# A change to a kernel

A Trainium2 kernel in raw Bass for eight cores. Each change is traced through the code before it is run; then its result is given, and at the end why.

## The inputs

From the reference program:

~~~python
kernel_name = 'mk_adaln_d1_jaxref_2048_7e5292'
~~~

The reference program's inputs, by name, type and shape, before any split over the cores:

~~~text
L0_attn_x: float32 [8, 2048, 2048]
L0_attn_Wq: float32 [2048, 2048]
L0_attn_Wk: float32 [2048, 512]
L0_attn_Wv: float32 [2048, 512]
L0_attn_Wo: float32 [2048, 2048]
L0_ffn_gate_w: float32 [2048, 6144]
L0_ffn_up_w: float32 [2048, 6144]
L0_ffn_down_w: float32 [6144, 2048]
L0_ffn_gate_scale: float32 [6144]
L0_ffn_up_scale: float32 [6144]
L0_ffn_down_scale: float32 [2048]
L0_c: float32 [8, 2048]
L0_wmod: float32 [2048, 12288]
~~~

## The kernel

This version passes the check below. Parts that the changes do not touch are left out, as marked.

~~~python
import math
from contextlib import ExitStack
import numpy as np
import concourse.bass as bass
import concourse.mybir as mybir
from concourse.bass_utils import run_bass_kernel_spmd
F32 = mybir.dt.float32
BF16 = mybir.dt.bfloat16
F8 = mybir.dt.float8e4
AF = mybir.ActivationFunctionType
ALU = mybir.AluOpType
AX = mybir.AxisListType
D = 2048
# ... lines 14 to 16 left out
I = 6144
# ... lines 18 to 21 left out
SA, CA, GA_, SB, CB, GB_ = range(6)
# ... lines 23 to 58 left out
def dense_order():
# ... lines 60 to 67 left out
    order += [("wo", t) for t in range(4, 64)]
    return order
ORDER = dense_order()
IDX = {key: i for i, key in enumerate(ORDER)}
# ... lines 72 to 80 stand in the diff
    return (b + 2) % 4
def key_blocks(qc):
    return min(qc + 1, 5)
def build():
    nc = bass.Bass("TRN2", target_bir_lowering=False)
    stack = ExitStack()
    def dram(name, shape, dtype, kind):
        return nc.dram_tensor(name, shape, dtype, kind=kind).ap()
    xin = dram("x", [T, D], F32, "ExternalInput")
    wq = dram("wq", [D, H * HD], F32, "ExternalInput")
    wk = dram("wk", [D, HK * HD], F32, "ExternalInput")
# ... lines 92 to 99 stand in the diff
    ds_p = dram("ds_p", [1, D], F32, "ExternalInput")
    ident = dram("ident", [128, 128], F32, "ExternalInput")
    mask = dram("mask", [128, 2, 128], F32, "ExternalInput")
# ... lines 103 to 108 stand in the diff
        assert off % 32 == 0 and off + size <= LIMIT, (name, off, size)
        return nc.alloc_sbuf_tensor_at(name, shape, dtype, offset=off)
    O_S = BASE
    id_bf = sb("id_bf", [128, 128], BF16, O_S)
# ... lines 113 to 115 left out
    csil = sb("csil", [128, 16], F32, O_S + 1600)
    gsus = sb("gsus", [128, 96], F32, O_S + 1664)
# ... lines 118 to 126 left out
    ones = sb("ones", [128, 128], F32, O_S + 3232)
    csilb = sb("csilb", [128, 16], BF16, O_S + 4288)
    sab = sb("sab", [128, 16], BF16, O_S + 4320)
    gac = sb("gac", [128, 3, 16], F32, O_S + 4352)
    bias = sb("bias", [128, 2, 4], F32, O_S + 4256)
# ... lines 132 to 142 stand in the diff
    k_fm = [sb("k_fm%d" % g, [128, T], BF16, off) for g, off in
# ... lines 144 to 168 stand in the diff
    xs = [sb("xs%d" % i, [128, D], F32, off) for i, off in
          enumerate((O_A + 4096, O_A + 20480, O_H + 49152, O_H + 57344))]
    wq0 = [sb("wq0%d" % i, [128, 8, 512], BF16, O_A + 16384 * i + 4096)
           for i in range(2)]
    xh_at = [O_A + 16384 * (2 + i // 3) + 4096 * (i % 3) for i in range(6)]
    xh_at += [O_A, O_A + 16384]
# ... lines 175 to 185 stand in the diff
    def sem(name):
        return stack.enter_context(nc.semaphore(name))
# ... lines 188 to 191 left out
    d_wa = [sem("d_wa%d" % i) for i in range(4)]
    d_sah = [sem("d_sah%d" % i) for i in range(2)]
# ... lines 194 to 203 stand in the diff
    d_h2 = [sem("d_h2%d" % i) for i in range(2)]
    d_yx = [sem("d_yx%d" % i) for i in range(2)]
    d_y = [sem("d_y%d" % i) for i in range(2)]
# ... lines 207 to 212 left out
    ln_xh = sem("ln_xh")
# ... lines 214 to 216 left out
    l2_mm = sem("l2_mm")
    l2_ev = sem("l2_ev")
# ... lines 219 to 222 left out
    dt_mm = sem("dt_mm")
    dt_fr = [sem("dt_fr%d" % i) for i in range(2)]
# ... lines 225 to 230 left out
    at_av = sem("at_av")
    at_ae = sem("at_ae")
# ... lines 233 to 241 stand in the diff
    gb_ok = sem("gb_ok")
    dn_pc = sem("dn_pc")
    dn_mm = sem("dn_mm")
    dn_ev = sem("dn_ev")
    dn_y = sem("dn_y")
    def slab(w, c0, n=512):
        return w[:, c0:c0 + n].rearrange("(c p) n -> p c n", p=128)
    def done(*tile):
        return IDX[tile] + 1
    def freed(e, *tile):
        t = IDX[tile]
        e.wait_ge(dt_fr[t % 2], t // 2 + 1)
# ... lines 254 to 258 left out
    def x1_landed(e):
        e.wait_ge(d_x1[0], 96)
        e.wait_ge(d_x1[1], 80)
        e.wait_ge(d_x1[2], 80)
    def sync_program(e):
# ... lines 264 to 275 left out
        def store_h2(i):
            e.wait_ge(l2_ev, i + 1)
            i -= 32
            e.dma_start(h2s[:, i // 16, i % 16, :],
                        h2st[:, i % 3, :]).then_inc(d_hs[i % 3], 16)
        e.wait_ge(dt_mm, done("q", 15, 3))
# ... lines 282 to 285 left out
        for w in range(64):
            tc = w // 4
            if w % 4 == 3:
                e.wait_ge(wo_x1, w + 1)
                e.dma_start(x1s[tc * 128:(tc + 1) * 128, :],
                            x1c[tc % 3][:, :]).then_inc(d_x1[tc % 3], 16)
                if 1 <= tc and tc + 2 < 16:
                    e.wait_ge(d_x1[(tc - 1) % 3], 16 * ((tc - 1) // 3 + 1))
                    e.wait_ge(ln_xh, 16 + tc)
                    load_x(tc + 2)
            if w in LN2_WO:
# ... lines 297 to 316 stand in the diff
                s, tok = t // 8, f * 1024 + t % 8 * 128
                if g >= 2:
                    e.wait_ge(dn_y, g - 1)
# ... lines 320 to 325 stand in the diff
                g = 32 * f + t
                s, tok = t // 8, f * 1024 + t % 8 * 128
                e.wait_ge(dn_y, g + 1)
                e.dma_start(yout[tok:tok + 128, s * 512:(s + 1) * 512],
# ... lines 330 to 335 stand in the diff
        e.dma_start(id_bf[:, :], ident).then_inc(d_k, 16)
        e.dma_start(s_mask[:, :, :], mask).then_inc(d_m, 16)
        def load_ca(s):
            e.dma_start(wa[s][:, :, :], slab(wmod, CA * D + s * 512)
                        ).then_inc(d_wa[s], 16)
        def load_sa(i):
            if i < 2:
                e.wait_ge(dt_mm, done("m", CA, 0))
            else:
                e.wait_ge(dt_mm, done("sa", i - 2))
            e.dma_start(sah[:, i % 2, :, :], slab(wmod, SA * D + i * 256, 256)
                        ).then_inc(d_sah[i % 2], 16)
        def load_wb(slot, w, c0):
            e.dma_start(wb[:, slot, :, :], slab(w, c0)).then_inc(d_wb[slot], 16)
# ... lines 350 to 367 left out
        for g in range(1, 4):
            e.tensor_scalar(k_fm[g][:, :], k_fm[g][:, :], bias[:, 1, g:g + 1], None,
                            ALU.add).then_inc(kb_p, 1)
        for i in range(1, 3):
            e.wait_ge(dt_mm, done("m", *MODS[i - 1]))
            load_mod(*MODS[i])
        for i in range(3, 6):
            e.wait_ge(dt_mm, done("m", *MODS[i - 1]))
            load_mod(*MODS[i])
        e.wait_ge(dt_mm, done("m", *MODS[5]))
        load_wb(0, wq, 1024)
        e.wait_ge(dt_mm, done("q", 7, 3))
        load_mod(*MODS[6])
        e.wait_ge(dt_mm, done("m", *MODS[6]))
        load_mod(*MODS[7])
        e.wait_ge(dt_mm, done("m", *MODS[7]))
        load_wb(1, wq, 1536)
        e.wait_ge(dt_mm, done("q", 11, 3))
        load_mod(GA_, 0)
        for s in range(4):
            if s < 3:
                e.wait_ge(dt_mm, done("m", GA_, s))
# ... lines 390 to 404 stand in the diff
                else:
                    e.wait_ge(dn_pc, 5 * (o // 6) + o % 6 + 1)
            e.dma_start(d8[n % 8][:, :, :],
# ... lines 408 to 443 stand in the diff
            for c in range(4):
                mm = e.transpose(dst.bitcast(BF16)[:, c * 128:(c + 1) * 128],
                                 chunks[c][:, dc * 128:(dc + 1) * 128], id_bf[:, :])
            return mm
        def ln1_tile(L):
            b, dc = LN1[L]
            if dc == 0:
                e.wait_ge(ln_xh, 4 * (b + 1))
# ... lines 452 to 454 left out
            four(bank(L % 4), xh1[k:k + 4], dc).then_inc(ln_mm, 1)
        def ln2_tile(i, base):
# ... lines 457 to 465 stand in the diff
                j, kc = i // 16, i % 16
                mm = e.matmul(out[:, j:j + 1], w[:, kc, j * 128:(j + 1) * 128],
                              vec[:, kc:kc + 1], start=(kc == 0), stop=(kc == 15))
            return mm
        def dense(tile, lo=0, hi=16):
            t = IDX[tile]
            out = bank(6 + t % 2)
            if lo == 0 and t >= 2:
                e.wait_ge(dt_fr[t % 2], t // 2)
            if tile[0] == "m" and tile[1] == CA:
                s = tile[2]
                e.wait_ge(d_wa[s], 16)
                mm = columns(out, wa[s], csilb, 4)
            elif tile[0] == "row":
                q = tile[1]
                if lo == 0:
                    e.wait_ge(one_ok, 1)
                    e.wait_ge(ga_di, q + 1)
                for kc in range(lo // 4, hi // 4):
                    mm = e.matmul(out[:, kc * 128:(kc + 1) * 128], ones[:, :],
# ... lines 486 to 567 left out
        for m in range(NSL):
# ... lines 569 to 604 left out
            if 2 <= m < 258:
# ... lines 606 to 610 left out
                for b in range(nb):
                    mm = e.transpose(
                        bank(4).bitcast(BF16)[:, b * 128:(b + 1) * 128],
                        s_p[:, it % 3, b * 128:(b + 1) * 128], id_bf[:, :])
                mm.then_inc(at_tr, 1)
            for part in todo[1:]:
                dense(*part)
            if m >= 6 and (m - 6) % 4 == 0 and m - 6 < 256:
# ... lines 619 to 625 left out
                for b in range(nb):
                    mm = e.matmul(
# ... lines 628 to 631 left out
                mm.then_inc(at_av, 1)
        for w in range(4, 64):
# ... lines 634 to 681 stand in the diff
                    if n < 0 or n >= 24:
                        continue
                    g = 24 * f + n
# ... lines 685 to 693 stand in the diff
                    for mi in range(8):
                        m = pc * 8 + mi
                        mm = e.matmul(bank(tc),
                                      fuse[:, m, tc * 128:(tc + 1) * 128],
                                      d8[g % 8][:, mi, :],
                                      start=(m == 0), stop=(m == NM - 1))
                    if pc == 5:
                        mm.then_inc(dn_mm, 1)
                    elif tc == 7:
                        mm.then_inc(dn_pc, 1)
    def vector_program(e):
        own = [0]
        def mark(ins):
            own[0] += 1
            ins.then_inc(dv, 1)
        def settle():
            e.wait_ge(dv, own[0])
        def spread(n):
# ... lines 712 to 714 left out
            e.tensor_scalar(vare[:, n:n + 1], mv[:, n, 1:2], EPS, None,
                            ALU.add).then_inc(ln_var, 1)
# ... lines 717 to 741 left out
        def column_evict(tile, dst, plus=0.0):
# ... lines 743 to 805 left out
        def gate_row(dst, src, sg):
            settle()
            mark(e.tensor_scalar(sg, src, 0.0, 2.0, ALU.is_ge, ALU.mult))
            settle()
            return e.scalar_tensor_tensor(dst, sg, 1.0, src, ALU.subtract, ALU.mult)
# ... lines 811 to 863 left out
        for m in range(NSL):
# ... lines 865 to 876 left out
            if 1 <= m < 257:
# ... lines 878 to 883 left out
                e.tensor_scalar(s_p[:, it % 3, 0:w], s_p[:, it % 3, 0:w],
                                rsum[:, it % 2:it % 2 + 1], None,
                                ALU.mult).then_inc(at_nm, 1)
            if m >= 7 and (m - 7) % 4 == 0 and m - 7 < 256:
# ... lines 888 to 890 left out
                e.tensor_scalar(
# ... lines 892 to 894 left out
                    bias[:, 0, g:g + 1], None, ALU.add).then_inc(at_ae, 1)
            for tile, lo, hi in PLAN[m]:
# ... lines 897 to 900 left out
                elif tile[0] == "wo":
                    wo_evict(tile[1])
                elif tile[0] == "row":
                    ga_evict(tile[1])
                    if tile[1] < 2:
# ... lines 906 to 971 stand in the diff
            e.sqrt(sd[:, n:n + 1], vare[:, n:n + 1]).then_inc(ln_sd, 1)
        def ln1_evict(L):
            b, dc = LN1[L]
            e.wait_ge(ln_mm, L + 1)
            e.activation(h[:, b, dc, :], bank(L % 4).bitcast(BF16)[:, 0:512],
                         AF.Identity, bias=0.0,
                         scale=modc[:, 1, dc:dc + 1]).then_inc(ln_ea, 1)
        def ln2_normal(n):
            e.wait_ge(ln_rs, n - 15)
            e.activation(xh2[n // 4 - 4][:, n % 4, :], x1c[(n - 16) % 3][:, :],
                         AF.Identity, bias=nmr[:, n:n + 1],
                         scale=rstd[:, n:n + 1]).then_inc(ln_xh, 1)
        def ln2_evict(i, base):
            b, dc = i // 16, i % 16
            e.wait_ge(l2_mm, i + 1)
            if b < 2:
                dst = h2b[b][:, dc, :]
            else:
                k = i - 32
# ... lines 991 to 997 stand in the diff
            t = IDX["v", tc]
            e.wait_ge(dt_mm, t + 1)
            for i in range(2):
                ins = e.copy(v_two[i][:, :, tc * 128:(tc + 1) * 128],
                             bank(6 + t % 2)[:, i * 256:(i + 1) * 256]
                             .rearrange("p (a b) -> p a b", a=2))
            ins.then_inc(dt_fr[t % 2], 1)
        def k_evict(tt, kh):
            t = IDX["k", tt, kh]
            e.wait_ge(dt_mm, t + 1)
            e.copy(k_fm[kh][:, tt * 512:(tt + 1) * 512],
                   bank(6 + t % 2)).then_inc(dt_fr[t % 2], 1)
        e.wait_ge(d_c, 32)
        e.activation(csil[:, :], cvec[:, :], AF.Silu, bias=0.0,
                     scale=1.0).then_inc(c_sil, 1)
# ... lines 1013 to 1032 left out
        for m in range(258):
# ... lines 1034 to 1043 left out
            if m < 256:
# ... lines 1045 to 1048 left out
                e.activation(s_p[:, m % 3, 0:w],
                             PSf[:, m % 2 * 1024:m % 2 * 1024 + w],
                             AF.Exp, bias=negmax[:, m % 2:m % 2 + 1],
                             scale=-1.0,
                             accum_out=esum[:, m % 2:m % 2 + 1]).then_inc(at_ex, 1)
        e.wait_ge(at_av, 64)
        for w in range(3, 64):
            if w % 4 == 3:
                root(16 + w // 4)
            if w % 4 == 1 and w >= 5:
# ... lines 1059 to 1078 stand in the diff
        block.tensor(tensor_program)
        block.vector(vector_program)
        block.scalar(scalar_program)
    stack.close()
    return nc
def _host_consts():
# ... lines 1085 to 1088 left out
    mask[:, 1, :] = np.where(j <= i, 0.0, BIG)
    return mask, np.eye(128, dtype=np.float32)
def kernel(**inputs):
    f32 = lambda a: np.ascontiguousarray(np.asarray(a, np.float32))
# ... lines 1093 to 1106 stand in the diff
        "ds_p": f32(inputs["L0_ffn_down_scale"]).reshape(1, D),
        "ident": ident,
# ... lines 1109 to 1122 left out
~~~

## The check

Each version is built for the chip and then run in the instruction-level simulator with its race detector on. The run must end, and the outputs must be finite and agree with the reference within bounds. A version can fail by a data race, a semaphore race, a deadlock, NaN or inf, wrong values, a read of memory that it has not written, or a refusal by the build. The simulator fills memory that was never written with NaN and refuses most reads of bytes that still belong to an earlier tile.

## Change 1, to the kernel above

~~~diff
--- before.py
+++ after.py
@@ -72,9 +72,13 @@
 LN1 = [(b, dc) for b in range(4) for dc in range(16)]
 LN2_WO = {w0 + i: (16 * b + 2 * i, 16 * b + 2 * i + 2)
           for b, w0 in enumerate((19, 35, 51)) for i in range(8)}
-LN2_FF = {2 + i: (48 + 2 * i, 50 + 2 * i) for i in range(8)}
-FF_ACC = {52 + 10 * s + i: (s, i) for s in range(4) for i in range(4)}
-FF_MOD = {56: 0, 66: 1, 76: 2, 86: 3}
+STEPS = ["g1", "g5", "u1", "u5", "g6", "g2", "u6", "u2", "g7", "g3", "u7", "u3", "g4", "u4"]
+NPAIR = 24
+LN2_PAIRS = 8
+GB_FIRST, GB_EACH = 1, 6
+GB_ROW = [GB_FIRST + (16 * s + 15) // GB_EACH + 1 for s in range(4)]
+def step_done(q, name):
+    return 14 * q + STEPS.index(name) + 1
 DN_LAG = [6 * tc // 8 for tc in range(8)]
 NSL = 262
 def pos(b):
@@ -92,8 +96,8 @@
     wv = dram("wv", [D, HK * HD], F32, "ExternalInput")
     wo = dram("wo", [H * HD, D], F32, "ExternalInput")
     wmod = dram("wmod", [D, 6 * D], F32, "ExternalInput")
-    gw = dram("gw", [D, I], F32, "ExternalInput")
-    uw = dram("uw", [D, I], F32, "ExternalInput")
+    gw = dram("gw", [128, NPAIR, 4096], F32, "ExternalInput")
+    uw = dram("uw", [128, NPAIR, 4096], F32, "ExternalInput")
     dw = dram("dw", [I, D], F32, "ExternalInput")
     c_p = dram("c_p", [128, 16], F32, "ExternalInput")
     gu_p = dram("gu_p", [128, 96], F32, "ExternalInput")
@@ -103,6 +107,7 @@
     yout = dram("y", [T, D], F32, "ExternalOutput")
     x1s = dram("x1s", [T, D], F32, "Internal")
     h2s = dram("h2s", [128, 2, 16, 512], BF16, "Internal")
+    gbs = dram("gbs", [128, D], F32, "Internal")
     BASE, LIMIT = 16640, 229344
     def sb(name, shape, dtype, off):
         size = int(np.prod(shape[1:])) * mybir.dt.size(dtype)
@@ -132,11 +137,16 @@
     O_C = O_S + 4608
     gdi = sb("gdi", [128, 2, 4, 128], F32, O_C)
     wot = sb("wot", [128, 2, 512], F32, O_C)
-    gacc = sb("gacc", [128, 512], F32, O_C)
+    p5s = sb("p5s", [128, 2, 512], F32, O_C)
+    yt = sb("yt", [128, 2, 512], F32, O_C)
     O_H = O_C + 4096
     h = sb("h", [128, 4, 16, 512], BF16, O_H)
     wos = sb("wos", [128, 4, 16, 512], BF16, O_H)
     fuse = sb("fuse", [128, NM, 1024], BF16, O_H)
+    ds_b = sb("ds_b", [128, 4, 512], F32, O_H + 25 * 2048)
+    gacc = sb("gacc", [128, 512], F32, O_H + 29 * 2048)
+    gsg = sb("gsg", [128, 512], F32, O_H + 30 * 2048)
+    grow = sb("grow", [128, 512], F32, O_H + 31 * 2048)
     O_A = O_H + 65536
     at = sb("at", [128, 4, 16, 512], BF16, O_A)
     O_K = O_A + 65536
@@ -144,25 +154,33 @@
             enumerate((O_A + 45056, O_A + 61440, O_K + 4096, O_K + 12288))]
     v_two = [sb("v_two0", [128, 2, 8192], BF16, O_A + 12288),
              sb("v_two1", [128, 2, 4096], BF16, O_K)]
-    gu8 = sb("gu8", [128, 2, 2, 16, 512], F8, O_A + 32768)
+    ws = sb("ws", [128, 2, 8, 512], BF16, O_A + 16384)
+    raw_at = (O_A + 40960, O_A + 57344, O_K + 8192)
+    gu8 = [sb("gu8%d" % i, [128, 2, 16, 256], F8, off) for i, off in enumerate(raw_at)]
     ga_b = sb("ga_b", [128, D], F32, O_K)
-    gb_b = sb("gb_b", [128, D], F32, O_K)
-    ds_b = sb("ds_b", [128, 4, 512], F32, O_K + 8192)
-    yx = sb("yx", [128, 2, 512], F32, O_K + 8192)
-    yt = sb("yt", [128, 2, 512], F32, O_K + 12288)
     O_B = O_K + 16384
     wb = sb("wb", [128, 2, 16, 512], BF16, O_B)
     x1c = [sb("x1c%d" % i, [128, D], F32, off) for i, off in
            enumerate((O_B + 16384, O_B + 24576, O_K + 8192))]
-    ws = sb("ws", [128, 16, 512], BF16, O_B + 16384)
+    tw = [sb("tw%d" % i, [128, 8, 128], BF16, O_B + (24576 if i < 4 else 16384) + i % 4 * 2048)
+          for i in range(8)]
+    gbr = sb("gbr", [128, 2, 512], F32, O_B + 24576 + 4096)
     O_Q = O_B + 32768
     q_fm = sb("q_fm", [128, 2, 4, 512], BF16, O_Q)
     s_p = sb("s_p", [128, 3, 640], BF16, O_Q + 8192)
     s_pt = sb("s_pt", [128, 2, 5, 4, 128], BF16, O_Q + 12032)
     h2st = sb("h2st", [128, 3, 512], BF16, O_Q + 16384)
-    sy = sb("sy", [128, 2, 512], BF16, O_Q + 19456)
+    sy = sb("sy", [128, 4, 512], BF16, O_Q + 19456)
+    yx = sb("yx", [128, 2, 512], F32, O_Q + 19456)
     h2b = [sb("h2b0", [128, 16, 512], BF16, O_B),
            sb("h2b1", [128, 16, 512], BF16, O_Q)]
+    a11, a12 = h2b[0][:, 0:8, :], h2b[0][:, 8:16, :]
+    a21, a22 = h2b[1][:, 0:8, :], h2b[1][:, 8:16, :]
+    s1 = a21
+    s2_b = sb("s2_b", [128, 8, 512], BF16, O_A + 49152)
+    s3_b = sb("s3_b", [128, 8, 512], BF16, O_A + 32768)
+    s4_b = sb("s4_b", [128, 8, 512], BF16, O_K)
+    s2, s3, s4 = s2_b[:, :, :], s3_b[:, :, :], s4_b[:, :, :]
     wa = [sb("wa%d" % i, [128, 16, 512], BF16, off) for i, off in
           enumerate((O_Q, O_H + 16384, O_H + 32768, O_K))]
     sah = sb("sah", [128, 2, 16, 256], BF16, O_Q)
@@ -175,11 +193,9 @@
     xh1 = [sb("xh1%d" % i, [128, D], BF16, xh_at[i]) for i in range(8)]
     xh2 = [sb("xh2%d" % b, [128, 4, D], BF16, off) for b, off in
            enumerate((O_Q, O_A + 32768, O_A + 49152, O_A))]
-    d8 = [sb("d8%d" % i, [128, 8, 512], F8, O_B + 16384 + 4096 * i)
-          for i in range(4)]
-    d8.append(sb("d84", [128, 8, 512], F8, O_C))
-    d8 += [sb("d8%d" % i, [128, 8, 512], F8, O_A + 49152 + 4096 * (i - 5))
-           for i in range(5, 8)]
+    d8_at = [off + 4096 * i for off in raw_at for i in range(2)]
+    d8_at += [O_B + 16384, O_B + 20480]
+    d8 = [sb("d8%d" % i, [128, 8, 512], F8, off) for i, off in enumerate(d8_at)]
     PSf = nc.alloc_psum_tensor("PSf", [128, 4096], F32)
     def bank(i, w=512):
         return PSf[:, 512 * i:512 * i + w]
@@ -194,10 +210,12 @@
     d_wq0 = sem("d_wq0")
     d_wb = [sem("d_wb%d" % i) for i in range(2)]
     d_wo = [sem("d_wo%d" % i) for i in range(4)]
-    d_ws = sem("d_ws")
+    d_ws = [sem("d_ws%d" % i) for i in range(2)]
+    d_gs = sem("d_gs")
+    d_gb = [sem("d_gb%d" % i) for i in range(2)]
     d_xr = [sem("d_xr%d" % i) for i in range(3)]
     d_x1 = [sem("d_x1%d" % i) for i in range(3)]
-    d_gu = [sem("d_gu%d" % i) for i in range(2)]
+    d_gu = [sem("d_gu%d" % i) for i in range(3)]
     d_d8 = [sem("d_d8%d" % i) for i in range(8)]
     d_ds = sem("d_ds")
     d_hs = [sem("d_hs%d" % i) for i in range(3)]
@@ -233,9 +251,13 @@
     wo_x1 = sem("wo_x1")
     ga_di = sem("ga_di")
     one_ok = sem("one_ok")
-    gb_ac = sem("gb_ac")
-    gg_mm = sem("gg_mm")
-    gu_mm = sem("gu_mm")
+    gb_st = sem("gb_st")
+    gb_rd = sem("gb_rd")
+    sa_ok = sem("sa_ok")
+    tw_ok = sem("tw_ok")
+    wp_mm = sem("wp_mm")
+    wx_a = sem("wx_a")
+    wx_d = sem("wx_d")
     gu_si = sem("gu_si")
     gu_fu = sem("gu_fu")
     gb_mm = sem("gb_mm")
@@ -297,20 +319,24 @@
                 for i in range(*LN2_WO[w]):
                     if i >= 32:
                         store_h2(i)
-        for i in range(48, 64):
-            store_h2(i)
-        x1_landed(e)
-        e.wait_ge(ln_xh, 32)
+        e.wait_ge(dt_mm, done("wo", 63))
         for s in range(4):
             e.dma_start(ds_b[:, s, :], ds_p[:, s * 512:(s + 1) * 512]
                         .partition_broadcast(128)).then_inc(d_ds, 16)
+        for p in range(NPAIR):
+            if p < LN2_PAIRS:
+                store_h2(48 + 2 * p)
+                store_h2(49 + 2 * p)
+            if p in GB_ROW:
+                s = GB_ROW.index(p)
+                e.wait_ge(gb_ok, s + 1)
+                e.dma_start(gbs[:, s * 512:(s + 1) * 512], grow[:, :]
+                            ).then_inc(d_gs, 16)
         e.wait_ge(d_hs[0], 16 * 11)
         e.wait_ge(d_hs[1], 16 * 11)
         e.wait_ge(d_hs[2], 16 * 10)
-        e.wait_ge(gu_mm, 96)
-        for b in range(2):
-            e.dma_start(h2b[b][:, :, :], h2s[:, b, :, :]).then_inc(d_h2[b], 16)
-        e.wait_ge(gb_ok, 4)
+        x1_landed(e)
+        e.wait_ge(d_gs, 64)
         for f in range(2):
             def load_yx(t):
                 g = 32 * f + t
@@ -320,6 +346,18 @@
                 e.dma_start(yx[:, g % 2, :],
                             x1s[tok:tok + 128, s * 512:(s + 1) * 512]
                             ).then_inc(d_yx[g % 2], 16)
+            def load_gbr(s):
+                if s >= 2:
+                    e.wait_ge(dn_ev, 32 * f + 8 * (s - 1))
+                e.dma_start(gbr[:, s % 2, :], gbs[:, s * 512:(s + 1) * 512]
+                            ).then_inc(d_gb[s % 2], 16)
+            e.wait_ge(wp_mm, 14 * NPAIR * (f + 1))
+            if f == 0:
+                for b in range(2):
+                    e.dma_start(h2b[b][:, :, :], h2s[:, b, :, :]).then_inc(d_h2[b], 16)
+            load_gbr(0)
+            load_gbr(1)
+            e.wait_ge(gu_fu, 4 * NPAIR * (f + 1))
             load_yx(0)
             load_yx(1)
             for t in range(32):
@@ -330,6 +368,8 @@
                             yt[:, g % 2, :]).then_inc(d_y[g % 2], 16)
                 if t + 2 < 32:
                     load_yx(t + 2)
+                if t in (7, 15):
+                    load_gbr(t // 8 + 2)
         e.wait_ge(d_y[0], 512)
         e.wait_ge(d_y[1], 512)
     def gpsimd_program(e):
@@ -390,15 +430,18 @@
                 load_mod(GA_, s + 1)
             e.wait_ge(dt_mm, done("q", 12 + s, 3))
             e.dma_start(wos[:, s, :, :], slab(wo, s * 512)).then_inc(d_wo[s], 16)
-        def load_gu(n):
-            p = n % 12
-            e.dma_start(gu8[:, n % 2, 0, :, :], slab(gw, p * 512)).then_inc(
-                d_gu[n % 2], 16)
-            e.dma_start(gu8[:, n % 2, 1, :, :], slab(uw, p * 512)).then_inc(
-                d_gu[n % 2], 16)
+        def load_gu(q):
+            for i, w in enumerate((gw, uw)):
+                e.dma_start(gu8[q % 3][:, i, :, :],
+                            w[:, q % NPAIR, :].rearrange("p (c n) -> p c n", c=16)
+                            ).then_inc(d_gu[q % 3], 16)
+        def pair_read(q):
+            e.wait_ge(wp_mm, 14 * (q + 1))
         def load_d8(n):
-            s, pc = n % 24 // 6, n % 6
+            f, s, pc = n // 24, n % 24 // 6, n % 6
             o = n - 8
+            if n % 24 < 8:
+                pair_read(24 * f + min(21 + n % 24 // 2, 23))
             if o >= 0:
                 if o % 6 == 5:
                     e.wait_ge(dn_mm, 8 * (o // 6 + 1))
@@ -408,36 +451,42 @@
                         dw[pc * 1024:(pc + 1) * 1024, s * 512:(s + 1) * 512]
                         .rearrange("(c p) n -> p c n", p=128)).then_inc(
                             d_d8[n % 8], 16)
-        def load_gb(s):
-            e.dma_start(ws[:, :, :], slab(wmod, GB_ * D + s * 512)).then_inc(d_ws, 16)
+        def load_gb(h):
+            if h >= 2:
+                e.wait_ge(gb_st, 8 * (h - 1))
+            s, k = h // 2, h % 2
+            e.dma_start(ws[:, h % 2, :, :],
+                        wmod[1024 * k:1024 * (k + 1),
+                             GB_ * D + s * 512:GB_ * D + (s + 1) * 512]
+                        .rearrange("(c p) n -> p c n", p=128)).then_inc(d_ws[h % 2], 16)
         e.wait_ge(l2_mm, 32)
         load_gu(0)
         e.wait_ge(l2_mm, 48)
         load_gu(1)
-        for p in range(2, 12):
-            e.wait_ge(gu_mm, 8 * (p - 1))
+        e.wait_ge(dt_mm, done("wo", 63))
+        load_gb(0)
+        load_gb(1)
+        e.wait_ge(ln_xh, 31)
+        e.wait_ge(d_x1[2], 80)
+        load_gu(2)
+        for p in range(3, NPAIR):
+            for h in range(6):
+                if GB_FIRST + (8 * h + 7) // GB_EACH + 3 == p:
+                    load_gb(h + 2)
+            pair_read(p - 3)
             load_gu(p)
-            if p == 6:
-                x1_landed(e)
-                e.wait_ge(ln_xh, 32)
-                load_gb(0)
-            if p in (8, 9, 10):
-                e.wait_ge(gb_ac, p - 7)
-                load_gb(p - 7)
-        e.wait_ge(gb_mm, 4)
         for n in range(24):
-            if n == 5:
-                e.wait_ge(gu_mm, 96)
             load_d8(n)
-        load_gu(12)
-        e.wait_ge(dn_mm, 32)
-        load_gu(13)
-        for p in range(14, 24):
-            e.wait_ge(gu_mm, 8 * (p - 1))
-            load_gu(p)
+        e.wait_ge(dn_mm, 24)
+        load_gu(NPAIR)
+        e.wait_ge(dn_pc, 17)
+        load_gu(NPAIR + 1)
+        e.wait_ge(dn_pc, 19)
+        load_gu(NPAIR + 2)
+        for p in range(3, NPAIR):
+            pair_read(NPAIR + p - 3)
+            load_gu(NPAIR + p)
         for n in range(24, 48):
-            if n == 29:
-                e.wait_ge(gu_mm, 192)
             load_d8(n)
     def tensor_program(e):
         def four(dst, chunks, dc):
@@ -457,9 +506,9 @@
             b, dc = i // 16, i % 16
             if dc == 0:
                 e.wait_ge(ln_xh, 20 + 4 * b)
-            if i >= 4:
+            if 4 <= i < 48:
                 e.wait_ge(l2_ev, i - 3)
-            four(bank(base + i % 4), [xh2[b][:, c, :] for c in range(4)], dc
+            four(bank(base), [xh2[b][:, c, :] for c in range(4)], dc
                  ).then_inc(l2_mm, 1)
         def columns(out, w, vec, n, lo=0, hi=16):
             for i in range(lo * n, hi * n):
@@ -634,48 +683,105 @@
             dense(("wo", w))
             if w in LN2_WO:
                 for i in range(*LN2_WO[w]):
-                    ln2_tile(i, 0)
+                    ln2_tile(i, i % 4)
+        def fresh(b):
+            e.matmul(bank(b), id_bf[:, :], a11[:, 0, :], start=True, stop=True,
+                     skip_group_check=True)
+        def product(b, w, act, begin, end):
+            for kc in range(8):
+                mm = e.matmul(bank(b), w[kc], act[:, kc, :], start=(begin and kc == 0),
+                              stop=(end and kc == 7), skip_group_check=True)
+            mm.then_inc(wp_mm, 1)
+        def raw(q, i, k, n):
+            return [gu8[q % 3][:, i, 8 * k + c, 128 * n:128 * (n + 1)] for c in range(8)]
+        def summed(i):
+            return [tw[i][:, c, :] for c in range(8)]
+        def free_gate(q, n, b):
+            if q == NPAIR:
+                e.wait_ge(dn_ev, 25 + b)
+            elif q > 0:
+                e.wait_ge(gu_si, 4 * (q - 1) + n)
+        def free_up(q, n, b):
+            if q == NPAIR:
+                e.wait_ge(dn_ev, 25 + b)
+            elif q > 0:
+                e.wait_ge(gu_fu, 4 * (q - 1) + n)
+        def pair(q):
+            f, p = q // NPAIR, q % NPAIR
+            e.wait_ge(d_gu[q % 3], 32 * (q // 3 + 1))
+            if q == 0:
+                e.wait_ge(l2_ev, 48)
+                fresh(1)
+                fresh(2)
+            if p == 0 and f == 1:
+                e.wait_ge(d_h2[0], 16)
+            free_gate(q, 1, 0)
+            if 0 < q <= LN2_PAIRS:
+                e.wait_ge(l2_ev, 48 + 2 * q - 1)
+            product(0, raw(q, 0, 0, 0), a11, True, False)
+            if p == 0:
+                e.wait_ge(sa_ok, 4 * f + 2)
+            e.wait_ge(tw_ok, 8 * q + 1)
+            free_gate(q, 2, 3)
+            if f == 0 and p - 1 in GB_ROW:
+                e.wait_ge(gb_rd, GB_ROW.index(p - 1) + 1)
+            product(3, summed(0), s1, True, True)
+            if q == 0:
+                e.wait_ge(dt_fr[0], (len(ORDER) + 1) // 2)
+                e.wait_ge(dt_fr[1], len(ORDER) // 2)
+                fresh(5)
+                fresh(6)
+            free_up(q, 1, 4)
+            if 0 < q <= LN2_PAIRS:
+                e.wait_ge(l2_ev, 48 + 2 * q)
+            product(4, raw(q, 1, 0, 0), a11, True, False)
+            e.wait_ge(tw_ok, 8 * q + 2)
+            free_up(q, 2, 7)
+            product(7, summed(1), s1, True, True)
+            if p == 0:
+                e.wait_ge(sa_ok, 4 * f + 3)
+            e.wait_ge(tw_ok, 8 * q + 3)
+            e.wait_ge(wx_a, 6 * q + 1)
+            product(1, summed(2), s2, False, False)
+            product(0, raw(q, 0, 1, 0), a12, False, True)
+            e.wait_ge(tw_ok, 8 * q + 4)
+            e.wait_ge(wx_a, 6 * q + 3)
+            product(5, summed(3), s2, False, False)
+            product(4, raw(q, 1, 1, 0), a12, False, True)
+            e.wait_ge(tw_ok, 8 * q + 5)
+            e.wait_ge(wx_a, 6 * q + 5)
+            product(2, summed(4), s3, False, False)
+            if q < LN2_PAIRS:
+                e.wait_ge(gu_si, 4 * q + 1)
+                ln2_tile(48 + 2 * q, 0)
+            if p == 0:
+                e.wait_ge(sa_ok, 4 * f + 4)
+            e.wait_ge(wx_d, 4 * q + 1)
+            product(1, raw(q, 0, 1, 1), s4, False, True)
+            e.wait_ge(tw_ok, 8 * q + 6)
+            e.wait_ge(wx_a, 6 * q + 6)
+            product(6, summed(5), s3, False, False)
+            if q < LN2_PAIRS:
+                e.wait_ge(gu_fu, 4 * q + 1)
+                ln2_tile(49 + 2 * q, 4)
+            if f == 0 and p in GB_ROW:
+                s = GB_ROW.index(p)
+                e.wait_ge(one_ok, 1)
+                e.wait_ge(gb_st, 16 * (s + 1))
+                e.wait_ge(gu_si, 4 * q + 2)
+                e.matmul(bank(3), ones[:, :], gacc[:, :], start=True, stop=True,
+                         skip_group_check=True).then_inc(gb_mm, 1)
+            e.wait_ge(wx_d, 4 * q + 2)
+            product(5, raw(q, 1, 1, 1), s4, False, True)
+            e.wait_ge(tw_ok, 8 * q + 7)
+            e.wait_ge(wx_d, 4 * q + 3)
+            product(2, summed(6), a22, False, True)
+            e.wait_ge(tw_ok, 8 * q + 8)
+            e.wait_ge(wx_d, 4 * q + 4)
+            product(6, summed(7), a22, False, True)
         for f in range(2):
-            for u in range(96):
-                g = 96 * f + u
-                p = 12 * f + u // 8
-                mi, tt = u % 8 // 2, u % 2
-                if u % 8 == 0:
-                    e.wait_ge(d_gu[p % 2], 32 * (p // 2 + 1))
-                if u == 0 and f == 0:
-                    e.wait_ge(l2_ev, 48)
-                if u < 2 and f == 1:
-                    e.wait_ge(d_h2[u], 16)
-                    e.wait_ge(dn_ev, 26 + 2 * u)
-                if g >= 2:
-                    e.wait_ge(gu_si, g - 1)
-                for kc in range(16):
-                    mm = e.matmul(bank(g % 2 * 2),
-                                  gu8[:, p % 2, 0, kc, mi * 128:(mi + 1) * 128],
-                                  h2b[tt][:, kc, :],
-                                  start=(kc == 0), stop=(kc == 15))
-                mm.then_inc(gg_mm, 1)
-                if g >= 2:
-                    e.wait_ge(gu_fu, g - 1)
-                for kc in range(16):
-                    mm = e.matmul(bank(g % 2 * 2 + 1),
-                                  gu8[:, p % 2, 1, kc, mi * 128:(mi + 1) * 128],
-                                  h2b[tt][:, kc, :],
-                                  start=(kc == 0), stop=(kc == 15))
-                mm.then_inc(gu_mm, 1)
-                if f == 0 and u in LN2_FF:
-                    for i in range(*LN2_FF[u]):
-                        if i < 52:
-                            e.wait_ge(dt_fr[0], (len(ORDER) + 1) // 2)
-                            e.wait_ge(dt_fr[1], len(ORDER) // 2)
-                        ln2_tile(i, 4)
-                if f == 0 and u in FF_MOD:
-                    s = FF_MOD[u]
-                    e.wait_ge(l2_ev, 64)
-                    e.wait_ge(one_ok, 1)
-                    e.wait_ge(gb_ac, s + 1)
-                    e.matmul(bank(4 + s), ones[:, :], gacc[:, :], start=True,
-                             stop=True).then_inc(gb_mm, 1)
+            for p in range(NPAIR):
+                pair(NPAIR * f + p)
             for rnd in range(24 + DN_LAG[7]):
                 for tc in range(8):
                     n = rnd - DN_LAG[tc]
@@ -685,9 +791,12 @@
                     s, pc = n // 6, n % 6
                     if tc == 0:
                         e.wait_ge(d_d8[g % 8], 16 * (g // 8 + 1))
-                    if tc == 0 and n == 0:
-                        e.wait_ge(gu_fu, 96 * (f + 1))
-                        e.wait_ge(gb_ok, 4)
+                    if tc == 0 and s == 0:
+                        e.wait_ge(gu_fu, 4 * NPAIR * f + 16 * (pc + 1))
+                    if n == 0 and tc < 4:
+                        e.wait_ge(gu_si, 4 * NPAIR * (f + 1) - (3, 1, 0, 2)[tc])
+                    elif n == 0:
+                        e.wait_ge(gu_fu, 4 * NPAIR * (f + 1))
                     q = 8 * (4 * f + s) + tc
                     if pc == 0 and q >= 8:
                         e.wait_ge(dn_ev, q - 7)
@@ -906,66 +1015,187 @@
                         ga_diagonals(tile[1] + 2)
                 else:
                     mod_columns(*tile[1:])
+        def s_three():
+            e.tensor_tensor(s3, a11, a21, ALU.subtract).then_inc(sa_ok, 1)
+        def s_one(f):
+            e.wait_ge(sa_ok, 4 * f + 1)
+            e.tensor_tensor(s1, a21, a22, ALU.add).then_inc(sa_ok, 1)
+        def s_two(f):
+            e.wait_ge(sa_ok, 4 * f + 2)
+            e.tensor_tensor(s2, s1, a11, ALU.subtract).then_inc(sa_ok, 1)
+        def s_four(f):
+            e.wait_ge(sa_ok, 4 * f + 3)
+            e.tensor_tensor(s4, a12, s2, ALU.subtract).then_inc(sa_ok, 1)
+        def weight_sum(q, i):
+            g = 8 * q + i
+            r = gu8[q % 3]
+            k = i % 2
+            b11, b12 = r[:, k, 0:8, 0:128], r[:, k, 0:8, 128:256]
+            b21, b22 = r[:, k, 8:16, 0:128], r[:, k, 8:16, 128:256]
+            t = tw[i][:, :, :]
+            if i < 2:
+                e.wait_ge(d_gu[q % 3], 32 * (q // 3 + 1))
+            if i in (2, 3, 6, 7):
+                e.wait_ge(tw_ok, g - 1 if i < 4 else g - 3)
+            if q > 0:
+                e.wait_ge(wp_mm, step_done(q - 1, ("g5", "u5", "g6", "u6",
+                                                   "g7", "u7", "g4", "u4")[i]))
+            if i < 2:
+                ins = e.tensor_tensor(t, b12, b11, ALU.subtract)
+            elif i < 4:
+                ins = e.tensor_tensor(t, b22, tw[i - 2][:, :, :], ALU.subtract)
+            elif i < 6:
+                ins = e.tensor_tensor(t, b22, b12, ALU.subtract)
+            else:
+                ins = e.tensor_tensor(t, b21, tw[i - 4][:, :, :], ALU.subtract)
+            ins.then_inc(tw_ok, 1)
+        def plus_p5(q, i):
+            e.wait_ge(wx_a, 6 * q + 5 + i)
+            e.tensor_tensor(bank(1 + 4 * i), bank(1 + 4 * i), p5s[:, i, :],
+                            ALU.add).then_inc(wx_d, 1)
+        def corner(q, i):
+            e.wait_ge(wp_mm, step_done(q, ("g7", "u7")[i]))
+            e.tensor_tensor(bank(3 + 4 * i), bank(2 + 4 * i), p5s[:, i, :],
+                            ALU.add).then_inc(wx_d, 1)
+        def fuse_tile(q, k, b, step, m, tt):
+            m += 2 * (q % NPAIR)
+            e.wait_ge(gu_si, 4 * q + k + 1)
+            if step is None:
+                e.wait_ge(wx_d, 4 * q + 4)
+            else:
+                e.wait_ge(wp_mm, step_done(q, step))
+            e.scalar_tensor_tensor(
+                fuse[:, m, tt * 512:(tt + 1) * 512], bank(b), gsus[:, 48 + m:49 + m],
+                sy[:, k, :], ALU.mult, ALU.mult).then_inc(gu_fu, 1)
+        def gb_steps(q, a, b):
+            for i in range(GB_EACH * (q - GB_FIRST) + a, GB_EACH * (q - GB_FIRST) + b):
+                if q < GB_FIRST or i >= 64:
+                    continue
+                s, kc = i // 16, i % 16
+                if kc % 8 == 0:
+                    e.wait_ge(d_ws[i // 8 % 2], 16 * (i // 16 + 1))
+                src = ws[:, i // 8 % 2, kc % 8, :]
+                if kc == 0:
+                    if s > 0:
+                        e.wait_ge(gb_mm, s)
+                    ins = e.tensor_scalar(gacc[:, :], src, csil[:, 0:1], None, ALU.mult)
+                else:
+                    e.wait_ge(gb_st, i)
+                    ins = e.scalar_tensor_tensor(gacc[:, :], src, csil[:, kc:kc + 1],
+                                                 gacc[:, :], ALU.mult, ALU.add)
+                ins.then_inc(gb_st, 1)
+        def gb_row(s):
+            dst, sg = grow[:, :], gsg[:, :]
+            e.wait_ge(gb_mm, s + 1)
+            e.wait_ge(d_ds, 64)
+            if s > 0:
+                e.wait_ge(d_gs, 16 * s)
+            settle()
+            mark(e.tensor_scalar(sg, bank(3), 0.0, 2.0, ALU.is_ge, ALU.mult))
+            settle()
+            e.scalar_tensor_tensor(dst, sg, 1.0, bank(3), ALU.subtract,
+                                   ALU.mult).then_inc(gb_rd, 1)
+            e.wait_ge(gb_rd, s + 1)
+            mark(e.scalar_tensor_tensor(dst, dst, 0.25, ds_b[:, s, :],
+                                        ALU.max, ALU.mult))
+            settle()
+            e.scalar_tensor_tensor(dst, sg, 1.0, dst, ALU.subtract,
+                                   ALU.mult).then_inc(gb_ok, 1)
         for w in range(4, 64):
             wo_evict(w)
             if w % 4 == 0:
                 ln2_scale(15 + w // 4)
+            if w == 45:
+                e.wait_ge(l2_ev, 32)
+                e.wait_ge(l2_mm, 32)
+                s_three()
+            if w == 47:
+                s_one(0)
+            if w == 58:
+                e.wait_ge(ln_xh, 30)
+                e.wait_ge(d_x1[1], 80)
+            if 58 <= w < 62:
+                weight_sum(0, w - 58)
+            if w == 62:
+                e.wait_ge(l2_mm, 48)
+                s_two(0)
         ln2_scale(31)
+        s_four(0)
+        e.wait_ge(ln_xh, 32)
+        e.wait_ge(d_x1[0], 96)
+        for i in (4, 5, 6):
+            weight_sum(0, i)
         for f in range(2):
-            for u in range(96):
-                g = 96 * f + u
-                m, tt = u // 8 * 4 + u % 8 // 2, u % 2
-                e.wait_ge(gu_si, g + 1)
-                e.wait_ge(gu_mm, g + 1)
-                e.scalar_tensor_tensor(
-                    fuse[:, m, tt * 512:(tt + 1) * 512], bank(g % 2 * 2 + 1),
-                    gsus[:, 48 + m:49 + m], sy[:, g % 2, :],
-                    ALU.mult, ALU.mult).then_inc(gu_fu, 1)
-                if f == 0 and u in FF_ACC:
-                    s, i = FF_ACC[u]
-                    if i == 0:
-                        e.wait_ge(d_ws, 16 * (s + 1))
-                        if s > 0:
-                            e.wait_ge(gb_mm, s)
-                    for kc in range(4 * i, 4 * i + 4):
-                        settle()
-                        if kc == 0:
-                            mark(e.tensor_scalar(gacc[:, :], ws[:, 0, :],
-                                                 csil[:, 0:1], None, ALU.mult))
-                        elif kc < 15:
-                            mark(e.scalar_tensor_tensor(
-                                gacc[:, :], ws[:, kc, :], csil[:, kc:kc + 1],
-                                gacc[:, :], ALU.mult, ALU.add))
-                        else:
-                            e.scalar_tensor_tensor(
-                                gacc[:, :], ws[:, kc, :], csil[:, kc:kc + 1],
-                                gacc[:, :], ALU.mult, ALU.add).then_inc(gb_ac, 1)
-                if f == 0 and u in FF_MOD:
-                    s = FF_MOD[u]
-                    dst = gb_b[:, s * 512:(s + 1) * 512]
-                    e.wait_ge(gb_mm, s + 1)
-                    e.wait_ge(d_ds, 64)
-                    sg = ds_b[:, s - 1, :] if s else gb_b[:, 1536:2048]
-                    mark(gate_row(dst, bank(4 + s), sg))
-                    settle()
-                    mark(e.scalar_tensor_tensor(dst, dst, 0.25, ds_b[:, s, :],
-                                                ALU.max, ALU.mult))
-                    settle()
-                    e.scalar_tensor_tensor(dst, sg, 1.0, dst, ALU.subtract,
-                                           ALU.mult).then_inc(gb_ok, 1)
+            if f == 1:
+                for i in range(2, 7):
+                    weight_sum(NPAIR, i)
+            for p in range(NPAIR):
+                q = NPAIR * f + p
+                if q == 15:
+                    e.wait_ge(d_gs, 64)
+                if q == 16:
+                    e.wait_ge(l2_mm, 64)
+                more = p + 1 < NPAIR
+                weight_sum(q, 7)
+                if f == 0:
+                    gb_steps(q, 0, 1)
+                if more:
+                    weight_sum(q + 1, 0)
+                if f == 0:
+                    gb_steps(q, 1, 3)
+                if more:
+                    weight_sum(q + 1, 1)
+                    weight_sum(q + 1, 2)
+                plus_p5(q, 0)
+                if f == 0:
+                    gb_steps(q, 3, 4)
+                if more:
+                    weight_sum(q + 1, 3)
+                plus_p5(q, 1)
+                fuse_tile(q, 0, 4, "u2", 0, 0)
+                corner(q, 0)
+                if more:
+                    weight_sum(q + 1, 4)
+                if f == 0:
+                    gb_steps(q, 4, 6)
+                corner(q, 1)
+                if f == 0 and p in GB_ROW:
+                    gb_row(GB_ROW.index(p))
+                fuse_tile(q, 1, 7, None, 1, 1)
+                if more:
+                    weight_sum(q + 1, 5)
+                fuse_tile(q, 2, 5, "u3", 1, 0)
+                if more:
+                    weight_sum(q + 1, 6)
+                fuse_tile(q, 3, 6, "u4", 0, 1)
             for t in range(32):
                 g = 32 * f + t
                 s = t // 8
                 e.wait_ge(dn_mm, g + 1)
                 if g >= 2:
                     e.wait_ge(d_y[g % 2], 16 * (g // 2))
-                e.tensor_tensor(yt[:, g % 2, :], bank(t % 8),
-                                gb_b[:, s * 512:(s + 1) * 512],
+                if t % 8 == 0:
+                    e.wait_ge(d_gb[s % 2], 32 * f + 16 * (s // 2 + 1))
+                e.tensor_tensor(yt[:, g % 2, :], bank(t % 8), gbr[:, s % 2, :],
                                 ALU.mult).then_inc(dn_ev, 1)
                 e.wait_ge(dn_ev, g + 1)
                 e.wait_ge(d_yx[g % 2], 16 * (g // 2 + 1))
                 e.tensor_tensor(yt[:, g % 2, :], yt[:, g % 2, :], yx[:, g % 2, :],
                                 ALU.add).then_inc(dn_y, 1)
+                if f == 0 and t in (2, 3, 4, 5):
+                    if t == 2:
+                        e.wait_ge(d_h2[0], 16)
+                        e.wait_ge(d_h2[1], 16)
+                        s_three()
+                    elif t == 3:
+                        s_one(1)
+                    elif t == 4:
+                        s_two(1)
+                    else:
+                        s_four(1)
+                if f == 0 and t == 29:
+                    weight_sum(NPAIR, 0)
+                    weight_sum(NPAIR, 1)
     def scalar_program(e):
         def root(n):
             e.wait_ge(ln_var, n + 1)
@@ -991,7 +1221,7 @@
                 dst = h2st[:, k % 3, :]
                 if k >= 3:
                     e.wait_ge(d_hs[k % 3], 16 * (k // 3))
-            e.activation(dst, bank(base + i % 4).bitcast(BF16)[:, 0:512],
+            e.activation(dst, bank(base).bitcast(BF16)[:, 0:512],
                          AF.Identity, bias=modc[:, 2, dc:dc + 1],
                          scale=modc[:, 3, dc:dc + 1]).then_inc(l2_ev, 1)
         def v_evict(tc):
@@ -1059,20 +1289,59 @@
                 ln2_normal(15 + w // 4)
             if w in LN2_WO:
                 for i in range(*LN2_WO[w]):
-                    ln2_evict(i, 0)
+                    ln2_evict(i, i % 4)
         ln2_normal(31)
-        for f in range(2):
-            for u in range(96):
-                g = 96 * f + u
-                m = u // 8 * 4 + u % 8 // 2
-                e.wait_ge(gg_mm, g + 1)
-                if g >= 2:
-                    e.wait_ge(gu_fu, g - 1)
-                e.activation(sy[:, g % 2, :], bank(g % 2 * 2), AF.Silu, bias=0.0,
-                             scale=gsus[:, m:m + 1]).then_inc(gu_si, 1)
-                if f == 0 and u in LN2_FF:
-                    for i in range(*LN2_FF[u]):
-                        ln2_evict(i, 4)
+        def spare(q, i):
+            e.wait_ge(wp_mm, step_done(q, ("g1", "u1")[i]))
+            if q == NPAIR:
+                e.wait_ge(dn_ev, (26, 30)[i])
+            elif q > 0:
+                e.wait_ge((gu_si, gu_fu)[i], 4 * (q - 1) + 3)
+            e.copy(bank(1 + 4 * i), bank(4 * i)).then_inc(wx_a, 1)
+        def keep_p5(q, i):
+            e.wait_ge(wp_mm, step_done(q, ("g5", "u5")[i]))
+            if q == 0:
+                e.wait_ge(wo_x1, 64)
+            elif q == NPAIR:
+                e.wait_ge(d_y[0], 256)
+                e.wait_ge(d_y[1], 256)
+            else:
+                e.wait_ge(wx_d, 4 * (q - 1) + 3 + i)
+            e.copy(p5s[:, i, :], bank(3 + 4 * i)).then_inc(wx_a, 1)
+        def spare_six(q, i):
+            e.wait_ge(wp_mm, step_done(q, ("g6", "u6")[i]))
+            if q == NPAIR:
+                e.wait_ge(dn_ev, (27, 31)[i])
+            elif q > 0:
+                e.wait_ge((gu_si, gu_fu)[i], 4 * q)
+            e.copy(bank(2 + 4 * i), bank(1 + 4 * i)).then_inc(wx_a, 1)
+        def gate_tile(q, k, b, step, m):
+            m += 2 * (q % NPAIR)
+            if step is None:
+                e.wait_ge(wx_d, 4 * q + 3)
+            else:
+                e.wait_ge(wp_mm, step_done(q, step))
+            if q == NPAIR and k == 0:
+                e.wait_ge(dn_y, 32)
+            elif q > 0:
+                e.wait_ge(gu_fu, 4 * (q - 1) + k + 1)
+            e.activation(sy[:, k, :], bank(b), AF.Silu, bias=0.0,
+                         scale=gsus[:, m:m + 1]).then_inc(gu_si, 1)
+        for q in range(2 * NPAIR):
+            spare(q, 0)
+            keep_p5(q, 0)
+            spare(q, 1)
+            keep_p5(q, 1)
+            spare_six(q, 0)
+            gate_tile(q, 0, 0, "g2", 0)
+            spare_six(q, 1)
+            if q < LN2_PAIRS:
+                ln2_evict(48 + 2 * q, 0)
+            gate_tile(q, 1, 3, None, 1)
+            gate_tile(q, 2, 1, "g3", 1)
+            if q < LN2_PAIRS:
+                ln2_evict(49 + 2 * q, 4)
+            gate_tile(q, 3, 2, "g4", 0)
     with nc.Block() as block:
         block.sync(sync_program)
         block.gpsimd(gpsimd_program)
@@ -1093,14 +1362,16 @@
     x = f32(inputs["L0_attn_x"])
     mask, ident = _host_consts()
     cols = lambda a, n: f32(np.asarray(a, np.float32).reshape(n, 128).T)
+    pieces = lambda a: f32(np.asarray(a, np.float32).reshape(16, 128, NPAIR, 256)
+                           .transpose(1, 2, 0, 3).reshape(128, NPAIR, 4096))
     common = {
         "wq": f32(inputs["L0_attn_Wq"]),
         "wk": f32(inputs["L0_attn_Wk"]),
         "wv": f32(inputs["L0_attn_Wv"]),
         "wo": f32(inputs["L0_attn_Wo"]),
         "wmod": f32(inputs["L0_wmod"]),
-        "gw": f32(inputs["L0_ffn_gate_w"]),
-        "uw": f32(inputs["L0_ffn_up_w"]),
+        "gw": pieces(inputs["L0_ffn_gate_w"]),
+        "uw": pieces(inputs["L0_ffn_up_w"]),
         "dw": f32(inputs["L0_ffn_down_w"]),
         "gu_p": f32(np.concatenate([cols(inputs["L0_ffn_gate_scale"], 48),
                                     cols(inputs["L0_ffn_up_scale"], 48)], 1)),
~~~

### Trace

1. The hunks in order.
 - Constants: `LN2_FF`, `FF_ACC` and `FF_MOD` go; `STEPS` (14 names), `NPAIR`=24, `GB_FIRST`=1, `GB_EACH`=6, `GB_ROW` and `step_done` come.
 - DRAM: `gw`/`uw` become [128, 24, 4096]; `gbs` is new.
 - SBUF: `p5s`, `yt`, `ds_b`, `gacc`, `gsg`, `grow`, `ws`, three `gu8` slots, eight `tw`, `gbr`, `sy`, `yx`, `s1..s4`, `d8` are placed or moved.
 - Semaphores: `d_ws` doubled, `d_gs`, `d_gb`, `d_gu` x3, `gb_st`, `gb_rd`, `sa_ok`, `tw_ok`, `wp_mm`, `wx_a`, `wx_d` new; `gb_ac`, `gg_mm`, `gu_mm` go.
 - Sync: `ds_b` load, h2 stores by pair, `grow` to `gbs`, then `gbr` loads.
 - GpSimd: new `load_gu`, `pair_read`, `load_gb` pacing.
 - Tensor: `pair(q)`, a seven-product scheme in banks 0 to 7.
 - Vector: activation sums, weight sums, `plus_p5`, `corner`, `fuse_tile`, `gb_steps`, `gb_row`.
 - Scalar: `spare`, `keep_p5`, `spare_six`, `gate_tile`.
 - Host: `pieces`.

2. Layout. `pieces` reshapes [2048, 6144] to (16,128,24,256), transposes to (128,24,16,256) and flattens to 4096 per pair. `load_gu` splits it with "p (c n) -> p c n", c=16, giving 16 x 256 = 4096. `gu8` is 2*16*256 = 8192 bytes. `raw_at` gives O_A+40960..49152, O_A+57344..65536 and O_K+8192..16384; `s3` ends at O_A+40960 and `s2` covers O_A+49152..57344, `s4` O_K..8192. No overlap among them.

3. Do the early writers overwrite live data? `tw0..3` cover x1c[1]; w=58 waits `ln_xh` 30 and `d_x1[1]` 80, five stores (chunks 1,4,7,10,13). `tw4..6` wait `ln_xh` 32 and `d_x1[0]` 96. `s3` over xh2[1] waits `l2_mm` 32, `s2` over xh2[2] waits `l2_mm` 48. These close.

4. Do ACT-written banks accumulate? `e.copy(bank(1 + 4 * i), bank(4 * i))` is followed by `product(1, summed(2), s2, False, False)` with no start. The Trainium skill's PSUM page says ScalarE and VectorE writes leave the has_written bits alone, and a matmul without the first flag adds where the bit is set. `fresh(1)`, `fresh(2)`, `fresh(5)`, `fresh(6)` write all 512 columns with start=True, so bits are set. No later start clears them between pairs: bank 0 and bank 4 transposes touch other banks. The down phase writes whole banks, leaving them set for f=1. Closed.

5. Bank order in a pair. `wx_a` increments in order spare0, keep0, spare1, keep1, six0, six1: 6q+1 to 6q+6. g6 waits 6q+1, u6 6q+3, g7 6q+5, u7 6q+6; `plus_p5(q,0)` waits 6q+5 and g3 waits `wx_d` 4q+1. `corner(q,0)` reads bank 2 after g7, and g4 waits `wx_d` 4q+3. `corner(q,1)` gives 4q+4, which u4 and `fuse_tile(q,1,...)` wait for. These orders hold provided Vector reaches each one.

6. Vector order in one pair: `weight_sum(q,7)`, gb_steps(0,1), weight_sum(q+1,0), gb_steps(1,3), two sums, `plus_p5(q,0)`, gb_steps(3,4), a sum, `plus_p5(q,1)`, `fuse_tile(q,0)`, `corner(q,0)`, a sum, gb_steps(4,6), `corner(q,1)`, then `gb_row` if p is in `GB_ROW`. Pair 0: `q < GB_FIRST`, nothing accumulates. Pair 1 handles i=0..5; pair 2 i=6..11; pair 3 i=12..17.

7. The GB_ROW values. `GB_FIRST + (16 * s + 15) // GB_EACH + 1`: s=0 gives 1+2+1=4; s=1 gives 1+5+1=7; s=2 gives 1+7+1=9; s=3 gives 1+10+1=12. The row matmul on `gacc` therefore issues in pairs 4, 7, 9, 12, one pair after the one holding the last index of the row.

8. Can the next row's first index come before that matmul? Row 0 ends at i=15, row 1 starts at i=16. In pair 3, `gb_steps(3, 4, 6)` runs range(6*2+4, 6*2+6) = 16, 17. For i=16: s=1, kc=0. First `d_ws[0]` 32 is required: `load_gb(2)` sits at p=5 in GpSimd (h=0: 1+7//6+3=5), waiting `gb_st` 8, reached in pair 2. That one arrives. Then `if s > 0: e.wait_ge(gb_mm, s)` demands `gb_mm` >= 1.

9. Who raises `gb_mm`? In the printed new code only `e.matmul(bank(3), ones[:, :], gacc[:, :], ...).then_inc(gb_mm, 1)`, under `if f == 0 and p in GB_ROW`; the old incrementer under `FF_MOD` is removed. The first is in pair 4, inside Tensor's program, after its u7.

10. Can Tensor reach pair 4 while Vector waits in pair 3? At the end of pair 3 Tensor executes `e.wait_ge(wx_d, 4 * q + 4)` = 16 before u4. `wx_d` gets 12 from pairs 0 to 2, then `plus_p5(3,0)` 13, `plus_p5(3,1)` 14, `corner(3,0)` 15. The sixteenth is `corner(3,1)`, placed after `gb_steps(q, 4, 6)`. Vector waits for `gb_mm` 1, which lies behind Tensor's wait for `wx_d` 16, which lies behind Vector's wait. The matmuls start in program order, so Tensor cannot skip ahead. The cycle is closed and independent of timing.

11. Can another engine break it? Scalar in pair 3 waits on `wx_d` 15 for `gate_tile(3,1)` and on g3, g4; it never raises `wx_d` or `gb_mm`. GpSimd only loads; at p=6 its `pair_read(3)` waits for `wp_mm` 56, which needs u4 of pair 3. Sync at p=4 waits for `gb_ok` 1. All join the stall.

12. Do pairs 0 to 2 stall or clash first? In pair 0 `weight_sum(0,7)` follows sums 0 to 6 already done; `ln2_tile(48,0)` waits `gu_si` 1, and Scalar's gate 0 waits g2, already issued. `ln2_tile(49,4)` waits `gu_fu` 1, and `fuse_tile(0,0)` precedes the corners. Pair 1's `gb_steps` need `d_ws[0]` 16, raised by `load_gb(0)`. The flow reaches pair 3.

13. Weighing: the layouts, accumulate bits and bank hand-offs traced close, and the one certain fault is the wait at i=16 in pair 3, met in the first feed-forward half on every schedule. The forecast is a run that stops with Vector on `gb_mm` and Tensor on `wx_d`.

Verdict before the run: it deadlocks (chance of passing: 4 in 100).

### Result

The version deadlocked.

~~~text
DeadlockException: Deadlock detected!
simulate(): machine quiescent with 5 timeline(s) still parked — deadlock:
  Core 0: PE waits for DVE, DVE waits for PE.
  Core 0: PE is stuck at I-9586 (EventSemaphore, just before kernel.py:692): wx_d (Sem188) is 15 and must be >= 16. DVE I-21711 (TensorTensor, kernel.py:1058) would add 1, but comes 5 instructions after I-21706, where DVE is stuck; 176 more instructions would add to it.
  Core 0: DVE is stuck at I-21706 (EventSemaphore, just before kernel.py:1081): gb_mm (Sem191) is 0 and must be >= 1. PE I-9714 (Matmult, kernel.py:772) would add 1, but comes 128 instructions after I-9586, where PE is stuck; 3 more instructions would add to it.
  Core 0: ACT is stuck at I-25929 (EventSemaphore, just before kernel.py:1300): wp_mm (Sem186) is 55 and must be >= 57. PE I-9594 (Matmult, kernel.py:692) would add 1, but comes 8 instructions after I-9586, where PE is stuck; 616 more instructions would add to it.
  Core 0: PL is stuck at I-707 (EventSemaphore, just before kernel.py:435): wp_mm (Sem186) is 55 and must be >= 56. PE I-9594 (Matmult, kernel.py:692) would add 1, but comes 8 instructions after I-9586, where PE is stuck; 616 more instructions would add to it.
  Core 0: SP is stuck at I-304 (EventSemaphore, just before kernel.py:301): l2_ev (Sem163) is 56 and must be >= 57. ACT I-25952 (Activation, kernel.py:1224) would add 1, but comes 23 instructions after I-25929, where ACT is stuck; 7 more instructions would add to it.
~~~

## Why change 1 failed

Another version passed the same check. Against the failing version:

~~~diff
--- before.py
+++ after.py
@@ -76,7 +76,9 @@
 NPAIR = 24
 LN2_PAIRS = 8
 GB_FIRST, GB_EACH = 1, 6
-GB_ROW = [GB_FIRST + (16 * s + 15) // GB_EACH + 1 for s in range(4)]
+GB_ROW = [GB_FIRST + 3 * s + 2 for s in range(4)]
+def gb_pair(h):
+    return GB_FIRST + 3 * (h // 2) + (8 * (h % 2) + 7) // GB_EACH
 def step_done(q, name):
     return 14 * q + STEPS.index(name) + 1
 DN_LAG = [6 * tc // 8 for tc in range(8)]
@@ -471,7 +473,7 @@
         load_gu(2)
         for p in range(3, NPAIR):
             for h in range(6):
-                if GB_FIRST + (8 * h + 7) // GB_EACH + 3 == p:
+                if gb_pair(h) + 3 == p:
                     load_gb(h + 2)
             pair_read(p - 3)
             load_gu(p)
@@ -1068,10 +1070,11 @@
                 fuse[:, m, tt * 512:(tt + 1) * 512], bank(b), gsus[:, 48 + m:49 + m],
                 sy[:, k, :], ALU.mult, ALU.mult).then_inc(gu_fu, 1)
         def gb_steps(q, a, b):
-            for i in range(GB_EACH * (q - GB_FIRST) + a, GB_EACH * (q - GB_FIRST) + b):
-                if q < GB_FIRST or i >= 64:
+            s, third = divmod(q - GB_FIRST, 3)
+            for kc in range(GB_EACH * third + a, min(GB_EACH * third + b, 16)):
+                if not 0 <= s < 4:
                     continue
-                s, kc = i // 16, i % 16
+                i = 16 * s + kc
                 if kc % 8 == 0:
                     e.wait_ge(d_ws[i // 8 % 2], 16 * (i // 16 + 1))
                 src = ws[:, i // 8 % 2, kc % 8, :]
~~~

Vector and Tensor wait on each other, in program order, during pair 3. `gb_steps` counts one flat index, six per pair from `GB_FIRST` = 1. Pair 3 therefore covers indices 12 to 17, and its last call, `gb_steps(q, 4, 6)`, takes 16 and 17. Index 16 is `kc == 0` of row 1, so Vector stops at `e.wait_ge(gb_mm, s)` with s = 1.

The only increment is the Tensor matmul of `gacc`, issued for p in `GB_ROW` = [4, 7, 9, 12], so first in pair 4. Before pair 4, Tensor must pass `e.wait_ge(wx_d, 4 * q + 4)` = 16 in pair 3. `wx_d` stands at 15, because `corner(q, 1)` follows the blocked call on Vector. This matches the message: `wx_d` 15 of 16 and `gb_mm` 0 of 1, with I-21711 five instructions behind I-21706 and I-9714 128 behind I-9586.

The repair cures it. The new `GB_ROW` is [3, 6, 9, 12], and the `gb_steps` lines with `third` and `min(..., 16)` give each row three whole pairs. Row 0 ends in pair 3, its matmul is issued there, and row 1 starts in pair 4.

The deciding rule comes from the code: each wait stands ahead of the increment that the other engine needs. A chip would hang too (not run), since no timing breaks the cycle.

The trace in hindsight. Steps 8 to 10 decided it: index 16 falls in pair 3, `gb_mm` first rises in pair 4, and `wx_d` 16 needs `corner(3,1)`. The message shows that same pair of waits.

Step 11 is false in "Sync at p=4 waits for `gb_ok` 1" as the place where Sync stalls. At p = 4 `store_h2(56)` comes first and waits for `l2_ev` 57; Sync is parked there with `l2_ev` at 56. The rest of that step holds: GpSimd is parked on `wp_mm` 56. Scalar has passed the pair 3 waits listed there and is parked on `wp_mm` 57, which is g1 of pair 4.

The result settles step 12's claim that the flow reaches pair 3. It does not test the second half, f = 1, including step 4's accumulate bits there.

To carry over. When per-row accumulation is spread over pipeline stages by a flat count, find the stage where each next row's first step falls. Check that the matmul releasing the shared accumulator is issued before the other engine needs anything placed after that step.
